# A change to a kernel

A Trainium2 kernel in Tile for eight cores. Each change is traced through the code before it is run; then its result is given, and at the end why.

## The inputs

From the reference program:

~~~python
kernel_name = 'mk_adaln_ffn_d1_seqx_r2_ff45a4'
~~~

The reference program's inputs, by name, type and shape, before any split over the cores:

~~~text
x: bfloat16 [32, 128, 2048]
cond_128: bfloat16 [32, 128]
fside_S_0: bfloat16 [128]
L0_cond_weight: bfloat16 [128, 32, 9]
L0_cond_c_weight: bfloat16 [128, 128]
L0_ffn_gate: bfloat16 [8, 16]
L0_ffn_kernel: bfloat16 [2048, 2048]
L0_ffn_bias: bfloat16 [2048]
L0_ffn_lora_A: bfloat16 [16, 32, 2048]
L0_ffn_lora_B: bfloat16 [16, 2048, 32]
L0_ffn_lora_A_shared: bfloat16 [32, 2048]
L0_ffn_lora_B_shared: bfloat16 [2048, 32]
~~~

## The kernel

This version passes the check below.

~~~python
from contextlib import ExitStack
from itertools import zip_longest
import ml_dtypes
import numpy as np
import concourse.bass as bass
import concourse.tile as tile
from concourse import mybir
from concourse.libnrt import PhysicalAddress, logical_to_physical_core_id
from concourse.masks import make_identity
from concourse.replica_groups import get_dma_mask_from_physical
BF16 = mybir.dt.bfloat16
F32 = mybir.dt.float32
ADD = mybir.AluOpType.add
MULT = mybir.AluOpType.mult
ENG = mybir.EngineType
GROUPS = [list(range(8))]
def input_shard_spec():
    every = ("core_a", "core_b", "hbm")
    return {
        "x": (every, None, None),
        "cond_128": (every, None),
        "L0_ffn_lora_A": (None, every, None),
        "L0_ffn_lora_B": (None, every, None),
        "L0_ffn_lora_A_shared": (every, None),
        "L0_ffn_lora_B_shared": (every, None),
    }
def _route(arm):
    rank = arm.logical % 8
    first = arm.logical - rank
    phys = [logical_to_physical_core_id(first + r, arm.node_id_4) for r in range(8)]
    pa = PhysicalAddress.from_phys(phys[0], node_id=arm.node_id_4)
    return rank, pa, [get_dma_mask_from_physical(p, phys[0]) for p in phys]
def kernel(tc, ins, outs):
    nc = tc.nc
    x = ins["x"]
    out = outs[0]
    NB, L, CB, PAD = 4, 2048, 4, 4
    diag = np.zeros((128, 24), np.float32)
    for p in range(128):
        diag[p, p % 8] = 1.0
        if p < 64:
            diag[p, 8 + p % 4] = 1.0
    for q in range(4):
        diag[64 + q, 12 + q] = 1.0
    for v in range(8):
        diag[96 + v, 16 + v] = 1.0
    diag_d = nc.inline_tensor(diag, name="lora_diag")
    spread = np.zeros((16, 256), np.float32)
    for a in range(16):
        spread[a, 8 * a : 8 * a + 8] = 1.0
        spread[a, 128 + 4 * a : 132 + 4 * a] = 1.0
    spread_d = nc.inline_tensor(spread.astype(ml_dtypes.bfloat16), name="lora_spread")
    with (
        ExitStack() as stack,
        tc.sbuf_pool(name="keep", bufs=1) as keep,
        tc.sbuf_pool(name="wpool", bufs=3) as wpool,
    ):
        x_pad = keep.tile([128, NB, PAD + L + 20], BF16, name="x_pad")
        x_nat = x_pad[:, :, PAD : PAD + L]
        hT = keep.tile([128, 16, NB * 128], BF16, name="hT")
        AT = keep.tile([128, 16, 2, 32], BF16, name="AT")
        AxZ = keep.tile([128, 128], BF16, name="AxZ")
        BT = keep.tile([128, L], BF16, name="BT")
        AxT = keep.tile([128, 2, 128], BF16, name="AxT")
        biasB = keep.tile([128, L], BF16, name="biasB")
        kern = ins["L0_ffn_kernel"][:, :].rearrange("(b B i) m -> b B i m", B=4, i=4)
        wt = [None] * CB
        def load_w(cb, eng, dst):
            loads = [
                eng.dma_start(out=dst[:, B], in_=kern[:, B, :, cb * 512 : (cb + 1) * 512]) for B in range(4)
            ]
            return loads[0]
        def new_w(cb):
            wt[cb] = wpool.tile([128, 4, 4, 512], BF16, name="wt")
        def prefetch_w(cb, after=None):
            new_w(cb)
            first = load_w(cb, nc.sync, wt[cb])
            if after is not None:
                tc.add_manual_dep(
                    first.ins, after.ins.name,
                    mybir.DependencyInfo(mybir.DependencyClass.Sync, mybir.DependencyReason.DATA),
                    reason="other transfers go first",
                )
        pmain = stack.enter_context(tc.psum_pool(name="pmain", bufs=4))
        ps1 = stack.enter_context(tc.psum_pool(name="ps1", bufs=4))
        def new_acc():
            return pmain.tile([128, 512], F32, name="pm")
        def main_mm(ps, cb, n, k0, k1, lo=0, hi=512, start=False, stop=False):
            mms = [
                nc.tensor.matmul(
                    ps[:, lo:hi],
                    lhsT=hT[:, kt, n * 128 : (n + 1) * 128],
                    rhs=wt[cb][:, kt // 4, kt % 4, lo:hi],
                    start=start and kt == k0,
                    stop=stop and kt == k1 - 1,
                )
                for kt in range(k0, k1)
            ]
            return mms[0]
        def low_rank(cb, accs, start, stop):
            for ps, n, lo, hi in accs:
                rows = slice(64 * (n % 2), 64 * (n % 2) + 64)
                nc.tensor.matmul(
                    ps[:, lo:hi],
                    lhsT=AxT[rows, n // 2, :],
                    rhs=BT[rows, cb * 512 + lo : cb * 512 + hi],
                    start=start,
                    stop=stop,
                )
        def add_bias(cb, n):
            cols = slice(cb * 512, (cb + 1) * 512)
            nc.vector.tensor_tensor(out=x_nat[:, n, cols], in0=x_nat[:, n, cols], in1=biasB[:, cols], op=ADD)
        def add_x(ps, cb, n, lo=0, hi=512):
            xs = x_nat[:, n, cb * 512 + lo : cb * 512 + hi]
            nc.vector.tensor_tensor(out=xs, in0=ps[:, lo:hi], in1=xs, op=ADD)
        ready = [None] * (CB + 1)
        def prepare(cb):
            if cb == CB:
                return
            accs = []
            for i, (_, n, lo, hi) in enumerate([p for p in pieces if p[0] == cb]):
                ps = ps1.tile([128, 512], F32, name="ps") if cb != 2 and i < 4 else new_acc()
                accs.append((ps, n, lo, hi))
            even = [a for a in accs if a[1] % 2 == 0]
            odd = [a for a in accs if a[1] % 2 == 1]
            order = [a for pair in zip_longest(odd, even) for a in pair if a is not None]
            low_rank(cb, order, True, False)
            ready[cb] = accs
        LAST = CB - 1, NB - 1
        cuts = {(CB - 1, 1): [0, 256, 512], (CB - 1, 2): [0, 256, 512], LAST: [0, 256]}
        pieces = []
        for cb in range(CB):
            for n in range(NB):
                at = cuts.get((cb, n), [0, 512])
                pieces += [(cb, n, lo, hi) for lo, hi in zip(at, at[1:])]
        stage = keep.tile([128, 2, 128], BF16, name="stage")
        x_stage = keep.tile([128, 2, 128], BF16, name="x_stage")
        def prepare_stage():
            add_bias(*LAST)
            for j in range(2):
                for h in range(2):
                    at = LAST[0] * 512 + 256 + 128 * h
                    nc.gpsimd.tensor_copy(
                        out=x_stage[64 * h : 64 * h + 64, j], in_=x_nat[64 * j : 64 * j + 64, LAST[1], at : at + 128]
                    )
        def compute_stage(j):
            cb, n = LAST
            ps = new_acc()
            tokens = slice(n * 128 + 64 * j, n * 128 + 64 * j + 64)
            for kt in range(-1, 16):
                for h in range(2):
                    lo = 256 + 128 * h
                    if kt < 0:
                        lhsT, rhs = AxZ[:, 64 * j : 64 * j + 64], BT[:, cb * 512 + lo : cb * 512 + lo + 128]
                    else:
                        lhsT, rhs = hT[:, kt, tokens], wt[cb][:, kt // 4, kt % 4, lo : lo + 128]
                    nc.tensor.matmul(
                        ps[64 * h : 64 * h + 64, 0:128], lhsT=lhsT, rhs=rhs, start=kt < 0, stop=kt == 15
                    )
            nc.vector.tensor_tensor(out=stage[:, j], in0=ps[:, 0:128], in1=x_stage[:, j], op=ADD)
        steps = []
        for p in pieces:
            cb, n, lo, hi = p
            mid = (lo + hi) // 2
            if cb == CB - 1 and hi - lo == 512:
                parts = [(cb, n, lo, mid, 0, 128), (cb, n, mid, hi, 0, 128)]
            elif (cb, n) == LAST:
                parts = [(*p, r, r + 32) for r in range(0, 128, 32)]
            elif cb == CB - 1 and n == NB - 2 and lo:
                parts = [(*p, 0, 64), (*p, 64, 128)]
            else:
                parts = [(*p, 0, 128)]
            for q in parts:
                rows = [q[4], q[5]] if q[5] - q[4] != 64 else [q[4], q[4] + 32, q[5]]
                stores = [(*q[:4], p0, p1) for p0, p1 in zip(rows, rows[1:])]
                steps.append(([(q, None)], [(q[2], q[3], 0, 128, None)] if q[4] == 0 else [], stores))
        cb, n = LAST
        for j, rows in enumerate(([0, 64], [64, 96, 128])):
            own = [(256 + 128 * h, 384 + 128 * h, 64 * j, 64 * j + 64, stage[64 * h : 64 * h + 64, j]) for h in range(2)]
            for p0, p1 in zip(rows, rows[1:]):
                at = p0 - 64 * j
                sends = [
                    ((cb, n, 256 + 128 * h, 384 + 128 * h, p0, p1), stage[64 * h + at : 64 * h + at + p1 - p0, j])
                    for h in range(2)
                ]
                steps.append((sends, own, [(cb, n, 256, 512, r, r + 32) for r in range(p0, p1, 32)]))
                own = []
        ov = out[:, :, :].rearrange("(r n) o m -> n o r m", n=NB)
        def deliver(cc, sems, lands, part, late):
            def landing(cb, n):
                return land[cb % (CB - 1)], n
            for arm in tc.SwitchCoreId([ENG.Pool, ENG.SP, ENG.Activation], n=256):
                rank, pa, masks = _route(arm)
                if rank == 0:
                    cc.wait_entry_barrier(synchronizes=lands)
                    each = sum(m.bit_count() for m in masks[1:])
                turn = 0
                for u, (sends, own, stores) in enumerate(part):
                    if rank != 0:
                        for (cb, n, lo, hi, p0, p1), src in sends:
                            spot, t = landing(cb, n)
                            if src is None:
                                src = x_nat[p0:p1, n, cb * 512 + lo : cb * 512 + hi]
                            cc.remote_dma(
                                spot[p0:p1, t, rank - 1, lo:hi],
                                src,
                                remote_sem=sems[u],
                                pid=pa.pnc,
                                routing_id=pa.rid,
                                dma_engine_mask=masks[rank],
                            )
                        continue
                    cb, n = stores[0][:2]
                    for lo, hi, p0, p1, src in own:
                        cols = slice(cb * 512 + lo, cb * 512 + hi)
                        nc.gpsimd.dma_start(
                            out=ov[n][p0:p1, 0, cols], in_=x_nat[p0:p1, n, cols] if src is None else src
                        )
                    got = []
                    for (cb, n, lo, hi, p0, p1), _ in sends:
                        spot, t = landing(cb, n)
                        got.append(spot[p0:p1, t, :, lo:hi])
                    cc.wait_inc(sems[u], each * len(sends), acquire=got)
                    for cb, n, lo, hi, p0, p1 in stores:
                        turn += 1
                        store = nc.gpsimd if not late else (nc.scalar if turn % 2 else nc.sync)
                        spot, t = landing(cb, n)
                        store.dma_start(
                            out=ov[n][p0:p1, 1:8, cb * 512 + lo : cb * 512 + hi], in_=spot[p0:p1, t, :, lo:hi]
                        )
        def compute(cb):
            if cb == 1:
                prefetch_w(3)
            for i, (ps, n, lo, hi) in enumerate(ready[cb]):
                if lo == 0 and (cb, n) != LAST:
                    add_bias(cb, n)
                last = i == len(ready[cb]) - 1
                half = 8 if last else 16
                main_mm(ps, cb, n, 0, half, lo, hi, stop=half == 16)
                if last:
                    prepare(cb + 1)
                    main_mm(ps, cb, n, half, 16, lo, hi, stop=True)
                add_x(ps, cb, n, lo, hi)
        with (
            tc.sbuf_pool(name="p1", bufs=1) as p1,
            ExitStack() as open_here,
        ):
            open_here.enter_context(
                tc.manual_schedule(engines={ENG.PE, ENG.Activation, ENG.DVE, ENG.SP, ENG.Pool})
            )
            XS = 1056
            w_sb = p1.tile([128, 32, 9], BF16, name="w_sb")
            nc.sync.dma_start(out=w_sb[:], in_=ins["L0_cond_weight"][:, :, :])
            nc.scalar.dma_start(out=x_nat[:, 0, 0:XS], in_=x[0, :, 0:XS])
            nc.sync.dma_start(out=x_nat[:, 0, XS:], in_=x[0, :, XS:])
            cw_sb = p1.tile([128, 128], BF16, name="cw_sb")
            nc.gpsimd.dma_start(out=cw_sb[:], in_=ins["L0_cond_c_weight"][:, :])
            condT = p1.tile([128, NB], BF16, name="condT")
            nc.scalar.dma_start(out=condT[:], in_=ins["cond_128"][:, :].rearrange("n d -> d n"))
            dummy = p1.tile([128, 512], BF16, name="dummy")
            nc.vector.memset(dummy[:], 0.0)
            warm = p1.tile([1, 8], F32, name="warm")
            nc.vector.memset(warm[:], 0.0)
            nc.scalar.copy(out=warm[:], in_=warm[:])
            ident = keep.tile([128, 128], BF16, name="ident")
            make_identity(nc, ident[:])
            nc.vector.memset(AxZ[0:64, :], 0.0)
            nc.vector.memset(x_pad[:, :, 0:PAD], 0.0)
            nc.vector.memset(x_pad[:, :, PAD + L :], 0.0)
            nc.sync.dma_start(out=x_nat[:, 1, :], in_=x[1, :, :])
            fside = p1.tile([128, 128], BF16, name="fside")
            nc.sync.dma_start(
                out=fside[:], in_=ins["fside_S_0"][:].rearrange("(u o) -> u o", u=1).broadcast_to([128, 128])
            )
            prefetch_w(0)
            g16 = p1.tile([128, 8], BF16, name="g16")
            nc.gpsimd.memset(g16[:], 0.0)
            nc.sync.dma_start(out=g16[0:16, :], in_=ins["L0_ffn_gate"][:, :].rearrange("b a -> a b"))
            spr = p1.tile([128, 256], BF16, name="spr")
            nc.gpsimd.memset(spr[:], 0.0)
            nc.sync.dma_start(out=spr[0:16, :], in_=spread_d[:, :])
            dg = p1.tile([128, 24], F32, name="dg")
            nc.sync.dma_start(out=dg[:], in_=diag_d[:, :])
            ga = p1.tile([128, 44], BF16, name="ga")
            ra = p1.tile([68, L], BF16, name="ra")
            raK = p1.tile([128, 16, 128], BF16, name="raK")
            nc.gpsimd.memset(raK[64:128], 0.0)
            nc.sync.dma_start(out=ra[0:64, :], in_=ins["L0_ffn_lora_A"][:, :, :].rearrange("a r l -> (a r) l"))
            nc.sync.dma_start(out=ra[64:68, :], in_=ins["L0_ffn_lora_A_shared"][:, :])
            nc.sync.dma_start(
                out=raK[96:104, 0:8, :],
                in_=ins["L0_ffn_lora_B_shared"][:, :].rearrange("(v k w) r -> v k (w r)", v=8, k=8),
            )
            rb = p1.tile([128, 1024], BF16, name="rb")
            nc.sync.dma_start(
                out=rb[:], in_=ins["L0_ffn_lora_B"][:, :, :].rearrange("a (v w) r -> (a v) (w r)", v=8)
            )
            nc.sync.dma_start(out=x_nat[:, 2, :], in_=x[2, :, :])
            nc.sync.dma_start(out=x_nat[:, 3, :], in_=x[3, :, :])
            nc.sync.dma_start(
                out=biasB[:],
                in_=ins["L0_ffn_bias"][:].rearrange("(u o) -> u o", u=1).broadcast_to([128, L]),
            )
            pd = ps1.tile([128, 512], F32, name="ps")
            def warm_up(times):
                for _ in range(times):
                    nc.tensor.matmul(pd[:], lhsT=dummy[:, 0:128], rhs=dummy[:], start=True, stop=True)
            warm_up(6)
            psw = ps1.tile([128, 9, 32], F32, name="ps")
            for k in range(9):
                for g in range(4):
                    rows = slice(32 * g, 32 * g + 32)
                    nc.tensor.matmul(
                        psw[rows, 8 - k, :], lhsT=w_sb[:, :, k], rhs=ident[:, rows], start=True, stop=True
                    )
            wg = p1.tile([128, 9, 32], BF16, name="wg")
            nc.scalar.copy(out=wg[:], in_=psw[:])
            pcw = ps1.tile([128, 128], F32, name="ps")
            nc.tensor.matmul(pcw[:], lhsT=cw_sb[:], rhs=ident[:], start=True, stop=True)
            cwT = p1.tile([128, 128], BF16, name="cwT")
            nc.scalar.copy(out=cwT[:], in_=pcw[:])
            warm_up(1)
            pcb = ps1.tile([128, NB, 128], F32, name="ps")
            for n in range(NB):
                nc.tensor.matmul(
                    pcb[:, n, :], lhsT=condT[:, n : n + 1].broadcast_to([128, 128]), rhs=cwT[:],
                    start=True, stop=True,
                )
            cb_sb = p1.tile([128, NB, 128], F32, name="cb_sb")
            nc.vector.tensor_tensor(
                out=cb_sb[:], in0=pcb[:],
                in1=fside[:].rearrange("p (u o) -> p u o", u=1).broadcast_to([128, NB, 128]), op=ADD,
            )
            offsets = [4, 13] + [m for m in range(-4, 20) if m not in (4, 13)]
            conv_sb = p1.tile([128, 512], F32, name="conv_sb")
            def conv_mm(n, accs):
                for m in offsets:
                    i0, i1 = max(0, m - 4), min(15, m + 4)
                    at = PAD + m
                    for g in range(4):
                        rows = slice(32 * g, 32 * g + 32)
                        nc.tensor.matmul(
                            accs[g][:, 32 * i0 : 32 * (i1 + 1)],
                            lhsT=x_pad[rows, n, at : at + L].rearrange("p (b j) -> p b j", j=16)[:, :, 0],
                            rhs=wg[rows, i0 - m + 4 : i1 - m + 5, :],
                            start=m == offsets[0],
                            stop=m == offsets[-1],
                        )
            def conv_add(n, accs):
                for g in range(4):
                    add, acc = nc.vector, accs[g]
                    if g == 0 and n in (0, 2):
                        add, acc = nc.gpsimd, conv_sb
                        if n == 0:
                            nc.scalar.copy(out=conv_sb[:], in_=accs[g][:])
                    add.tensor_tensor(
                        out=hT[:, :, n * 128 + 32 * g : n * 128 + 32 * g + 32],
                        in0=acc[:].rearrange("p (k o) -> p k o", o=32),
                        in1=cb_sb[:, n : n + 1, 32 * g : 32 * g + 32].broadcast_to([128, 16, 32]),
                        op=ADD,
                    )
            def conv(n, accs):
                conv_mm(n, accs)
                conv_add(n, accs)
            def conv_acc():
                return ps1.tile([128, 512], F32, name="ps")
            conv(0, [new_acc() for _ in range(4)])
            conv(1, [conv_acc() for _ in range(4)])
            nc.gpsimd.tensor_copy(out=ga[:, 32:44], in_=dg[:, 12:24])
            acc = [None] * NB
            acc[0] = new_acc()
            main_mm(acc[0], 0, 0, 0, 16, start=True)
            acc[1] = new_acc()
            main_mm(acc[1], 0, 1, 0, 2, start=True)
            pg = new_acc()[:, 0:16].rearrange("p (h b) -> p h b", h=2)
            for h in range(2):
                nc.tensor.matmul(
                    pg[:, h], lhsT=spr[:, 128 * h : 128 * h + 128], rhs=g16[:], start=True, stop=True
                )
            gb = p1.tile([128, 8, 8], BF16, name="gb")
            for h, (g, w) in enumerate(((gb[:], 8), (ga[:, 0:32].rearrange("p (b q) -> p b q", q=4), 4))):
                nc.vector.tensor_tensor(
                    out=g,
                    in0=pg[:, h].rearrange("p (b u) -> p b u", u=1).broadcast_to([128, 8, w]),
                    in1=dg[:, 8 * h : 8 * h + w].rearrange("p (u v) -> p u v", u=1).broadcast_to([128, 8, w]),
                    op=MULT,
                )
            raS = ra[:].rearrange("p (b k) -> p k b", k=16)
            nc.vector.tensor_copy(out=raK[0:68, 0:10], in_=raS[:, 0:10])
            nc.scalar.copy(out=raK[0:68, 10:16], in_=raS[:, 10:16])
            main_mm(acc[1], 0, 1, 2, 8)
            a2a_in = p1.tile([128, 2, 8, 128], BF16, name="a2a_in")
            a2a_out = p1.tile([128, 2, 8, 128], BF16, name="a2a_out")
            inA = a2a_in[:, 0].rearrange("p b (k t q) -> p k b t q", t=2, q=4)
            inB = a2a_in[:, 1].rearrange("p b (t v k) -> p k b t v", t=2, v=8)
            for h in range(2):
                cols = 36 if h else 44
                pla = (conv_acc() if h else new_acc())[:, 0 : 8 * cols].rearrange("p (k b) -> p k b", k=8)
                for k in range(8):
                    nc.tensor.matmul(
                        pla[:, k], lhsT=raK[:, 8 * h + k, :], rhs=ga[:, 0:cols], start=True, stop=True
                    )
                here = slice(8 * h, 8 * h + 8)
                nc.vector.tensor_copy(
                    out=inA[:, here, :, 0], in_=pla[:, :, 0:32].rearrange("p k (b q) -> p k b q", q=4)
                )
                def every(cols):
                    w = cols.stop - cols.start
                    return pla[:, :, cols].rearrange("p k (u v) -> p k u v", u=1).broadcast_to([128, 8, 8, w])
                nc.vector.tensor_copy(out=inA[:, here, :, 1], in_=every(slice(32, 36)))
                if h == 0:
                    sharedB = every(slice(36, 44))
            plb = conv_acc()[:].rearrange("p (k b v) -> p k b v", k=8, b=8)
            for k in range(8):
                nc.tensor.matmul(plb[:, k], lhsT=rb[:, 128 * k : 128 * k + 128], rhs=gb[:], start=True, stop=True)
            nc.scalar.copy(out=inB[:, :, :, 0], in_=plb)
            nc.scalar.copy(out=inB[:, :, :, 1], in_=sharedB)
            with tc.collective(replica_groups=GROUPS, shared_outs=[a2a_out[:]], sems=1) as cc:
                inc = cc.remote_dma_broadcast_einops(
                    a2a_out[:], a2a_in[:], remote_sem=cc.sems[0], rearrange="R P h S F -> S P h R F"
                )
                cc.wait_inc(cc.sems[0], inc, acquire=[a2a_out[:]])
            main_mm(acc[1], 0, 1, 8, 12)
            accs = [conv_acc() for _ in range(4)]
            conv_mm(2, accs)
            first_mm = main_mm(acc[1], 0, 1, 12, 16)
            for cb in (1, 2):
                prefetch_w(cb, first_mm)
            for h in range(2):
                nc.scalar.copy(
                    out=AT[:, 8 * h : 8 * h + 8].rearrange("p k t (s q) -> p s (k t) q", s=8),
                    in_=a2a_out[:, 0, :, 64 * h : 64 * h + 64].rearrange("p s (k q) -> p s k q", q=4),
                )
                if h == 0:
                    nc.scalar.copy(out=conv_sb[:], in_=accs[0][:])
            puts = [nc.gpsimd] + [nc.scalar] * 5 + [nc.gpsimd] * 2
            def place(i):
                put = puts[i]
                t, w = i // 4, i % 4
                (put.copy if put is nc.scalar else put.tensor_copy)(
                    out=BT[32 * t : 32 * t + 32, :].rearrange("r (s f w) -> r w s f", s=8, w=4)[:, w],
                    in_=a2a_out[32 * w : 32 * w + 32, 1, :, 64 * t : 64 * t + 64],
                )
            for i in range(4):
                place(i)
                if i == 0:
                    conv_add(2, accs)
            Ax = keep.tile([128, NB, 64], BF16, name="Ax")
            def ax_mm(n0):
                pax = ps1.tile([128, 2, 64], F32, name="ps")
                for n in range(2):
                    for kt in range(16):
                        nc.tensor.matmul(
                            pax[:, n, :], lhsT=hT[:, kt, (n0 + n) * 128 : (n0 + n + 1) * 128], rhs=AT[:, kt],
                            start=kt == 0, stop=kt == 15,
                        )
                nc.scalar.copy(out=Ax[:, n0 : n0 + 2], in_=pax[:])
            def ax_t(n0):
                paT = ps1.tile([128, 128], F32, name="ps")
                nc.tensor.matmul(
                    paT[:], lhsT=Ax[:, n0 : n0 + 2, :].rearrange("p n r -> p (n r)"), rhs=ident[:],
                    start=True, stop=True,
                )
                nc.scalar.copy(out=AxT[:, n0 // 2, :], in_=paT[:])
                if n0 == 2:
                    nc.scalar.copy(out=AxZ[64:128, :], in_=paT[64:128, :])
            ax_mm(0)
            for i in range(4, 8):
                place(i)
            acc[2] = new_acc()
            main_mm(acc[2], 0, 2, 0, 6, start=True)
            conv(3, [conv_acc() for _ in range(4)])
            nc.vector.tensor_copy(out=BT[64:128, :], in_=BT[0:64, :])
            for n in range(4):
                add_bias(0, n)
            prepare_stage()
            main_mm(acc[2], 0, 2, 6, 14)
            ax_t(0)
            main_mm(acc[2], 0, 2, 14, 16)
        with tc.sbuf_pool(name="landp", bufs=1) as landp:
            land = [landp.tile([128, NB, 7, 512], BF16, name=f"land{i}") for i in range(CB - 1)]
            early, late = steps[: 2 * NB], steps[2 * NB :]
            with tc.manual_schedule(engines={ENG.PE, ENG.DVE, ENG.SP, ENG.Pool, ENG.Activation}):
                lands = [land[0][:], land[1][:]]
                with tc.collective(replica_groups=GROUPS, shared_outs=lands, sems=len(early)) as cc:
                    ax_mm(2)
                    acc[3] = new_acc()
                    main_mm(acc[3], 0, 3, 0, 6, start=True)
                    ax_t(2)
                    main_mm(acc[3], 0, 3, 6, 8)
                    low_rank(0, [(acc[n], n, 0, 512) for n in range(3)], False, True)
                    low_rank(0, [(acc[3], 3, 0, 512)], False, False)
                    prepare(1)
                    for n in range(3):
                        add_x(acc[n], 0, n)
                    main_mm(acc[3], 0, 3, 8, 16, stop=True)
                    add_x(acc[3], 0, 3)
                    compute(1)
                    deliver(cc, cc.sems, lands, early, False)
                lands = [land[2][:], land[0][:]]
                with tc.collective(
                    replica_groups=GROUPS, shared_outs=lands, sems=len(late), stream="late"
                ) as cc:
                    compute(2)
                    compute(3)
                    for j in range(2):
                        compute_stage(j)
                    deliver(cc, cc.sems, lands, late, True)
~~~

## The check

Each version is built for the chip and then run in the instruction-level simulator with its race detector on. The run must end, and the outputs must be finite and agree with the reference within bounds. A version can fail by a data race, a semaphore race, a deadlock, NaN or inf, wrong values, a read of memory that it has not written, or a refusal by the build. The simulator fills memory that was never written with NaN and refuses most reads of bytes that still belong to an earlier tile. Tile gives a tile its slot at its first write; tiles of one tag take their slots in the order in which the code first writes them, while other ready work may be reordered; a deadlock over slots is found when the kernel is built. The race detector takes semaphore waits and drains, with what follows from them, as order. Queue order serves between TensorE's matmuls and transposes, except in the row-tile case below; on another engine it does not order a compute instruction's write after an earlier compute instruction's read, whatever the distance. It also counts as data races, when nothing orders them, two engines on one PSUM bank and 32-partition quadrant, reads included; two matmuls from different row tiles of one tiling mode into one bank and quadrant; and two Pool instructions in which different Q7 cores both read or both write the same 16 partitions, the cores being counted from each operand's start partition. A wait on an engine's compute instruction covers its earlier compute instructions. Most reads of SBUF or PSUM bytes last written under another tensor's name are refused, padding included.

## Change 1, to the kernel above

~~~diff
--- before.py
+++ after.py
@@ -114,20 +114,25 @@
             xs = x_nat[:, n, cb * 512 + lo : cb * 512 + hi]
             nc.vector.tensor_tensor(out=xs, in0=ps[:, lo:hi], in1=xs, op=ADD)
         ready = [None] * (CB + 1)
-        def prepare(cb):
-            if cb == CB:
-                return
-            accs = []
-            for i, (_, n, lo, hi) in enumerate([p for p in pieces if p[0] == cb]):
-                ps = ps1.tile([128, 512], F32, name="ps") if cb != 2 and i < 4 else new_acc()
-                accs.append((ps, n, lo, hi))
-            even = [a for a in accs if a[1] % 2 == 0]
-            odd = [a for a in accs if a[1] % 2 == 1]
-            order = [a for pair in zip_longest(odd, even) for a in pair if a is not None]
-            low_rank(cb, order, True, False)
-            ready[cb] = accs
+        def prepare(*cbs):
+            order = []
+            for cb in cbs:
+                here = pieces if cb < CB else []
+                ready[cb] = []
+                for c, n, lo, hi in here:
+                    if c == cb:
+                        ps = None
+                        if (c, n) != LAST:
+                            ps = new_acc() if cb == CB - 2 else ps1.tile([128, 512], F32, name="ps")
+                            order.append((cb, (ps, n, lo, hi)))
+                        ready[cb].append((ps, n, lo, hi))
+            even = [a for a in order if a[1][1] % 2 == 0]
+            odd = [a for a in order if a[1][1] % 2 == 1]
+            for pair in zip_longest(odd, even):
+                for cb, a in filter(None, pair):
+                    low_rank(cb, [a], True, False)
         LAST = CB - 1, NB - 1
-        cuts = {(CB - 1, 1): [0, 256, 512], (CB - 1, 2): [0, 256, 512], LAST: [0, 256]}
+        cuts = {(CB - 1, 2): [0, 256, 512], LAST: [0, 256]}
         pieces = []
         for cb in range(CB):
             for n in range(NB):
@@ -232,13 +237,19 @@
             if cb == 1:
                 prefetch_w(3)
             for i, (ps, n, lo, hi) in enumerate(ready[cb]):
+                if ps is None:
+                    ps = new_acc()
+                    nc.tensor.matmul(
+                        ps[:, lo:hi], lhsT=AxZ[:], rhs=BT[:, cb * 512 + lo : cb * 512 + hi],
+                        start=True, stop=False,
+                    )
                 if lo == 0 and (cb, n) != LAST:
                     add_bias(cb, n)
-                last = i == len(ready[cb]) - 1
+                last = i == len(ready[cb]) - 1 and cb == 1
                 half = 8 if last else 16
                 main_mm(ps, cb, n, 0, half, lo, hi, stop=half == 16)
                 if last:
-                    prepare(cb + 1)
+                    prepare(2, 3)
                     main_mm(ps, cb, n, half, 16, lo, hi, stop=True)
                 add_x(ps, cb, n, lo, hi)
         with (
~~~

### Trace

1. The hunks, in order.
 - `prepare(*cbs)` takes several column blocks, collects their accumulators into one `order`, and takes tiles from `pmain` (tag "pm", 4 buffers) when `cb == CB - 2`, otherwise from `ps1` (tag "ps", 4 buffers). The `LAST` piece gets `ps = None`.
 - `cuts` loses the entry `(CB - 1, 1)`, so block 3 has five pieces instead of six. This feeds `steps`, hence semaphores and landing regions.
 - `compute` opens a `pmain` tile for a `None` piece, with a matmul on `AxZ` and `BT`.
 - `last` is limited to `cb == 1`, and `prepare(2, 3)` replaces `prepare(cb + 1)`.

2. The pieces. Blocks 0 to 2 give four pieces of 512 columns each. Block 3 gives (0, 0:512), (1, 0:512), (2, 0:256), (2, 256:512), (3, 0:256). `prepare(1)` has `cb == CB - 2` false (1 against 2), so it takes four `ps1` tiles. `prepare(2, 3)` takes four `pmain` tiles for block 2, four `ps1` tiles for block 3, and None for `LAST`.

3. Does the change of `cuts` upset the number of semaphores? For block 3, n = 0 gives two parts by `hi - lo == 512`. n = 1 now takes the same branch and gives (0:256) and (256:512), the two pieces it had before. n = 2 gives one part for lo = 0 and two row halves for lo = 256. `LAST` gives four row parts, and the stage loop adds three. With four from block 2 the late list has 18 entries, as before, and `sems=len(late)` follows it in any case. Each step still sends what its stores read, and the `early` slice of 8 is untouched. This place is sound.

4. Is each bias added once? For block 3, `if lo == 0 and (cb, n) != LAST` fires for n = 0, n = 1 and the first half of n = 2. `prepare_stage` calls `add_bias(*LAST)`. Each row block receives one addition over 512 columns.

5. Is the new `AxZ[:]` matmul right? `AxZ[0:64, :]` is zeroed by `nc.vector.memset`, and rows 64 to 127 are written in `ax_t(2)` by `nc.scalar.copy(out=AxZ[64:128, :], in_=paT[64:128, :])`. Those rows are token block 3 of the pair that begins at n0 = 2, the same rows that `low_rank` reads for n = 3 as `AxT[64:128, 1, :]`. `BT[64:128]` is a copy of `BT[0:64]`, so the product over 128 rows equals the low-rank term, the zero half contributing nothing. Output is `ps[:, 0:256]`, inside one bank, with `start=True`; `main_mm` then accumulates with `stop=True`. The Trainium skill's PSUM page requires the first matmul of a group to carry the clearing flag, and this one does. Values are sound.

6. The order inside `prepare(2, 3)`. `order` is (2,0), (2,1), (2,2), (2,3), (3,0), (3,1), (3,2a), (3,2b). `odd` is (2,1), (2,3), (3,1). `even` is (2,0), (2,2), (3,0), (3,2a), (3,2b). The zip emits (2,1), (2,0), (2,3), (2,2), (3,1), (3,0), (3,2a), (3,2b); `filter(None, ...)` drops only the padding, since a tuple of two is truthy.

7. Have the four `pmain` tiles of block 2 a slot at that point? The previous holders are `acc[0]` to `acc[3]`. Their last readers are `add_x(acc[n], 0, n)` for n = 0, 1, 2 and `add_x(acc[3], 0, 3)`, all written before `compute(1)`. They depend on TensorE work that is also earlier. So the first four matmuls of the list proceed.

8. Have the four `ps1` tiles of block 3 a slot? The holders of the four `ps1` slots are the block-1 accumulators, first written by `prepare(1)` in the order n = 1, 0, 3, 2. In `compute(1)`, i = 0, 1, 2 run all sixteen k-tiles and `add_x`, so the tiles of n = 0, 1, 2 are released by VectorE without any later TensorE work. Three slots become free, serving (3,1), (3,0) and (3,2a).

9. What of the fourth, (3,2b)? At i = 3, `last` is true and `half` is 8. The code runs `main_mm(ps, cb, n, 0, half, lo, hi, stop=half == 16)` with k-tiles 0 to 7, then `prepare(2, 3)`, then `main_mm(ps, cb, n, half, 16, lo, hi, stop=True)`, then `add_x`. While `prepare(2, 3)` runs, the n = 3 tile of block 1 is half accumulated and holds a `ps1` slot. Live tiles of tag "ps" would be that one plus four of block 3: five against `bufs=4`.

10. The cycle, followed. The first write of tile (3,2b) needs the slot of block 1, n = 3. That slot is released after `add_x(ps, 1, 3)`. That addition reads the result of k-tiles 8 to 15. Those matmuls stand after the (3,2b) matmul in the TensorE stream.

11. Could the scheduler move k-tiles 8 to 15 ahead of the stalled matmul? Both stand within `tc.manual_schedule(engines={ENG.PE, ENG.DVE, ENG.SP, ENG.Pool, ENG.Activation})`, which names TensorE, so its written order is taken as its order; the body of that call is not printed. The skill's TensorE page lets the hardware pull only weight loads ahead, while matmuls stay in program order. Nothing else releases the slot.

12. Does an eight-bank total rescue it? `pmain` and `ps1` hold four banks each, all eight of PSUM, and tags do not lend slots to one another. At the stall `pmain` is full of block 2 as well. Before the change, the call at this point was `prepare(2)`, which asked only for `pmain` tiles, all released; block 3 was opened later, when every block-1 tile had ended.

13. Remaining places. In `compute(3)` the `LAST` tile and the two stage tiles are `pmain` tiles, taken after block-2 accumulators have been read out by `add_x`; no cycle there. `last` false for block 3 gives `half` 16 with `stop=True`, a whole accumulation. Bank sharing does not arise, since each live tile has its own bank; the run of three even-row matmuls at the end of the list goes to three different tiles. `wt[3]` is loaded by `prefetch_w(3)` at the start of `compute(1)`, unchanged, and `low_rank` reads only `AxT` and `BT`, both ready.

14. Weighing. The arithmetic, the bias and the step bookkeeping hold. The fault is the fifth `ps1` tile asked for while block 1, n = 3 is open. It follows from fixed counts and written order, so it should be met on every schedule that keeps TensorE order, and over slots it would be found when the kernel is built. The forecast is a deadlock; the residual doubt is only whether the unprinted scheduling call could reorder TensorE.

Verdict before the run: it deadlocks (chance of passing: 5 in 100).

### Result

The version deadlocked.

~~~text
concourse.bass_interp.DeadlockException: Deadlock detected!
Tile ps_972 (needed by I-980, InstMatmult from kernel.py::103) is waiting for a slot of tag 'ps' (without tag= or offset=, a tile's tag is its name) of pool 'ps1' (bufs=4); all of that tag's slots are held by ps_880, ps_969, ps_970, ps_971.
If the tiles on a line above must be live at the same time, raise bufs= for their tag or give some of them another tag.
Core 0, ins I-981, InstMatmult from kernel.py::90 deadlocked waiting for instruction I-980, InstMatmult from kernel.py::103 to start in instruction I-981
Core 0, ins I-982, InstMatmult from kernel.py::90 deadlocked waiting for instruction I-981, InstMatmult from kernel.py::90 to start in instruction I-982
Core 0, ins I-983, InstMatmult from kernel.py::90 deadlocked waiting for instruction I-982, InstMatmult from kernel.py::90 to start in instruction I-983
Core 0, ins I-989, InstTensorTensor from kernel.py::115 deadlocked waiting for instruction I-988, InstMatmult from kernel.py::90 to complete in instruction I-989
Core 0, ins I-990, BassTileSwitchBlock from kernel.py::197 deadlocked waiting for instruction I-989, InstTensorTensor from kernels/tile_
~~~

## Trying a fix

Steps 9 and 10 found it: ps_972 is tile (3,2b), opened by I-980; ps_880 is block 1, n = 3; ps_969 to ps_971 are block 3's others. I-981 to I-988 are k-tiles 8 to 15, I-989 its add_x. Uncutting (3,2) leaves three new tiles.

~~~diff
--- before.py
+++ after.py
@@ -133,5 +133,5 @@
                     low_rank(cb, [a], True, False)
         LAST = CB - 1, NB - 1
-        cuts = {(CB - 1, 2): [0, 256, 512], LAST: [0, 256]}
+        cuts = {LAST: [0, 256]}
         pieces = []
         for cb in range(CB):
~~~

`prepare(2, 3)` now asks `ps1` for (3,0), (3,1) and (3,2), which with the open block-1 tile makes four against `bufs=4`; `pmain` still gives four to block 2. The joint opening stays. For n = 2, `steps` takes the 512-column branch: two steps instead of three, so the late list has 17 entries and `sems=len(late)` follows. The remaining risk is a second fault that the build stop hid, in the transfers or the `AxZ` matmul; it looks small. Chance of passing: 89 in 100.

The patched version passed the check.

The run confirms that four `ps` tiles fit and that 17 late steps serve the transfers; the patched version was not run on a chip. The patch cures the fault and keeps the joint opening. It gives up the two halves of block 3, n = 2: their separate `add_x` and the sends by row halves, whose `elif` branch is now dead. Opening (3,2b) later, as a `pmain` tile in `compute(3)`, would keep them; that is untested.

## Why change 1 failed

The rule comes from the message and the code: once all slots of a tag are held, a further tile of that tag gets one only when an earlier one is released. A release that needs a matmul written behind the blocked one in TensorE order cannot come. Before the change, `prepare(2)` took only `pmain` tiles in the middle of block 1, and `prepare(3)` came in `compute(2)`, after block 1 had ended.

On a chip. The build stops while the instructions are being ordered, so no program exists and nothing reaches a chip.

The trace in hindsight. Steps 8 to 10 decided it, and the recount agrees with them, with the order in step 6 and with the 18 late steps in step 3.

Step 11 rested on the unprinted body of `tc.manual_schedule`. The message settles it for this build: the k-tile matmuls wait for the low-rank matmul to start and were not moved ahead.

No second fault was named, and none showed. The patched version keeps the `AxZ` matmul and the uncut n = 1 piece of block 3, but not the cut of n = 2.

To carry over. When a change opens accumulators for more blocks at one point, count the live tiles per tag there, including any accumulator only half finished, and check that the release of each needed slot does not depend on work queued behind the matmul that needs it. A release written later on another engine does no harm if everything it waits for can run without that matmul.
